# A change to a kernel

A Trainium2 kernel in raw Bass. Each change is traced through the code before it is run; then its result is given, and at the end why.

## The inputs

The reference program's inputs, by name, type and shape:

~~~text
x: float32 [32, 128, 128]
ctx_1024: float32 [32, 128, 128]
L0_xattn_Wq: float32 [128, 128]
L0_xattn_Wk: float32 [128, 128]
L0_xattn_Wv: float32 [128, 128]
L0_xattn_Wo: float32 [128, 128]
L0_xattn_bq: float32 [128]
L0_xattn_bk: float32 [128]
L0_xattn_bv: float32 [128]
L0_xattn_bo: float32 [128]
L0_ffn_gate_w: float32 [8, 128]
L0_ffn_w1: float32 [8, 512, 128]
L0_ffn_w2: float32 [8, 128, 512]
L1_xattn_Wq: float32 [128, 128]
L1_xattn_bq: float32 [128]
L1_xattn_Wk: float32 [128, 128]
L1_xattn_bk: float32 [128]
L1_xattn_Wv: float32 [128, 128]
L1_xattn_bv: float32 [128]
L1_xattn_Wo: float32 [128, 128]
L1_xattn_bo: float32 [128]
L1_ffn_Wr: float32 [8, 128]
L1_ffn_W1: float32 [8, 512, 128]
L1_ffn_b1: float32 [8, 512]
L1_ffn_W2: float32 [8, 128, 512]
L1_ffn_b2: float32 [8, 128]
L2_xattn_Wq1: float32 [16, 128, 8]
L2_xattn_Wk1: float32 [16, 128, 8]
L2_xattn_Wv1: float32 [16, 128, 8]
L2_xattn_bv1: float32 [16, 8]
L2_xattn_Wq2: float32 [16, 128, 8]
L2_xattn_Wk2: float32 [16, 128, 8]
L2_xattn_Wv2: float32 [16, 128, 8]
L2_xattn_bv2: float32 [16, 8]
L2_xattn_g1: float32 [128]
L2_xattn_be1: float32 [128]
L2_xattn_g2: float32 [128]
L2_xattn_be2: float32 [128]
L2_xattn_g3: float32 [128]
L2_xattn_be3: float32 [128]
L2_xattn_Wf1: float32 [128, 512]
L2_xattn_bf1: float32 [512]
L2_xattn_Wf2: float32 [512, 128]
L2_xattn_bf2: float32 [128]
L2_ffn_rW1: float32 [64, 128]
L2_ffn_rb1: float32 [64]
L2_ffn_ln_g: float32 [64]
L2_ffn_ln_b: float32 [64]
L2_ffn_rW2: float32 [8, 64]
L2_ffn_rb2: float32 [8]
L2_ffn_qW: float32 [8, 128, 128]
L2_ffn_qb: float32 [8, 128]
L2_ffn_kW: float32 [8, 128, 128]
L2_ffn_kb: float32 [8, 128]
L2_ffn_vW: float32 [8, 128, 128]
L2_ffn_vb: float32 [8, 128]
L2_ffn_oW: float32 [8, 128, 128]
L2_ffn_ob: float32 [8, 128]
L3_xattn_q_w: float32 [128, 128]
L3_xattn_q_b: float32 [128]
L3_xattn_k_w: float32 [128, 128]
L3_xattn_k_b: float32 [128]
L3_xattn_v_w: float32 [128, 128]
L3_xattn_v_b: float32 [128]
L3_xattn_o_w: float32 [128, 128]
L3_xattn_o_b: float32 [128]
L3_ffn_router_kernel_DE: float32 [128, 8]
L3_ffn_kernel_gating_EDF: float32 [8, 128, 256]
L3_ffn_kernel_up_EDF: float32 [8, 128, 256]
L3_ffn_kernel_down_EFD: float32 [8, 256, 128]
~~~

## The kernel

This version passes the check below. Parts that the changes do not touch are left out, as marked.

~~~python
from contextlib import ExitStack
import numpy as np
import concourse.bass as bass
from concourse import mybir
F32 = mybir.dt.float32
BF16 = mybir.dt.bfloat16
I32 = mybir.dt.int32
ALU = mybir.AluOpType
ACT = mybir.ActivationFunctionType
AX = mybir.AxisListType
P = 128
NSEQ = 32
NB = 2
STREAMS = 2
HALF = NSEQ // STREAMS
PAIRS = HALF // NB
NT = NB * P
H = 16
D = P // H
BANDS = 4
HB = H // BANDS
NE = 8
SCALE = float(D) ** -0.5
EPS = 1e-5
WINDOW = 64
NEG = -1e30
CH = 4
CH3 = 2
STEPS = 2 * NB + 4
HP = H // 2
HE = P // 2
EUNITS = HP * NB
REGION = HALF * P
TILES = (2 * HALF * P - NE) // P + NE
ZEROS = 512
CLEARINGS = 4
MOE_ROWS = -(-((NE - 1) * REGION + (TILES + 1) * P) // (CLEARINGS * ZEROS)) * CLEARINGS * ZEROS
MAX_TILES = REGION // P
BATCH = 4
# ... lines 40 to 46 stand in the diff
    "x_rest",
    "c_in",
    "ctx_kept",
    "ctx_in",
    "cleared",
    "ln_ready",
    "tail_ready",
    "var_ready",
    "rstd_ready",
    "split_ready",
    "keys_ready",
    "queries_ready",
    "r_ready",
    "router_in",
    "router_exp",
    "wts_ready",
    "slots_ready",
    "e_summed",
    "sent_ready",
    "pos_ready",
    "scattered",
    "plan_ready",
    "silu_ready",
    "gathered",
    "combined",
# ... lines 72 to 79 stand in the diff
        "L2v2", "L3q", "L3qs", "L3k", "L3ks", "L3v", "L3o"] + [f"E{m}{p}" for p in range(HP) for m in "qkvo"]
COLS = ["L0q", "L0k", "L1q", "L1k", "L3q", "L3qs", "L3k", "L3ks"] + [f"E{m}{p}" for p in range(HP) for m in "qk"] \
    + [f"f1{c}" for c in range(CH)] + ["g1", "be1", "g2", "be2"] + [f"{n}{i}" for n in ("L0q", "L1q") for i in range(HB)]
ROWS = ["L0v", "L0o", "L1v", "L1o", "L2v1", "L2v2", "L3v", "L3o", "g1", "be1", "g2", "be2", "g3", "be3",
        "bf2"]
ROUTERS = {0: 0, 1: 1, 3: 2}
class Counts:
    def __init__(self):
        self.n, self.seen = {}, {}
    def next(self, name, k=1):
        self.n[name] = self.n.get(name, 0) + k
        return self.n[name]
    def new(self, name, value):
        if value <= self.seen.get(name, 0):
            return False
        self.seen[name] = value
        return True
class Banks:
    def __init__(self):
        self.turn, self.uses, self.fills = {}, [0] * 8, {}
    def fill(self, ring, key):
        n = self.turn.get(ring, 0)
        self.turn[ring] = n + 1
        i = RINGS[ring][n % len(RINGS[ring])]
        self.uses[i] += 1
# ... lines 105 to 107 left out
def choose_order(streams):
    order, now, ready, last = [], 0.0, [HEAD_START * s for s in range(STREAMS)], [0.0] * STREAMS
    running = list(range(STREAMS))
    while running:
        at = [s for s in running if ready[s] <= now]
        s = min(at, key=lambda s: last[s]) if at else min(running, key=lambda s: ready[s])
# ... lines 114 to 131 left out
def build(nc, A, out, totals):
    with ExitStack() as ctx:
# ... lines 134 to 137 left out
        sem = {n: ctx.enter_context(nc.semaphore(n)) for n in SIGNALS}
        bank = [ctx.enter_context(nc.psum_tensor(f"bank{i}", [P, 512], F32)) for i in range(8)]
        banks = Banks()
        sent = [nc.dram_tensor(f"sent{s}", (MOE_ROWS, P), F32, kind="Internal").ap() for s in range(STREAMS)]
        answered = [nc.dram_tensor(f"answered{s}", (TILES * P, P), F32, kind="Internal").ap() for s in range(STREAMS)]
# ... lines 143 to 155 left out
        ident = sb("ident", [P, P])
# ... lines 157 to 176 left out
        qm, km = two("qm", [P, HB, NT]), two("km", [P, HB, NT], BF16)
        vaug = two("vaug", [P, NB, H, D + 1])
        mx = two("mx", [P, NB, H], BF16)
        ex = two("ex", [P, BANDS, HB, P])
        oT = [two(f"oT{b}_", [P, 512]) for b in range(NB)]
        rden = two("rden", [P, NB, H])
        att_tok, attT = two("att_tok", [P, NB, P]), two("attT", [P, NT])
        hid = two("hid", [P, 2, CH, NT])
        logit, top, lex, wts = (two(n, [P, NB, NE]) for n in ("logit", "top", "lex", "wts"))
        lmax, lsum = two("lmax", [P, NB]), two("lsum", [P, NB])
        cmp1 = [hh_tok[s][:, 0, :].rearrange("p (b e f) -> p b e f", b=NB, e=NE) for s in range(STREAMS)]
        cmp2 = [hh_tok[s][:, 1, :].rearrange("p (b e f) -> p b e f", b=NB, e=NE) for s in range(STREAMS)]
        picked = two("picked", [P, 2 * NB + 1, NE], BF16)
        count = two("count", [P, 2, 2 * NB + 1, NE])
        at_expert = two("at_expert", [P, 2 * NB, NE])
        pos, pos_f = two("pos", [P, PAIRS, 2 * NB], I32), two("pos_f", [P, PAIRS, 2 * NB])
        answer = two("answer", [P, PAIRS, 2 * NB], I32)
        shift = two("shift", [P, NE])
        slot_wts = two("slot_wts", [P, PAIRS, NB, 2])
        part = two("part", [P, NB, 2, NE])
        plan = two("plan", [P, PLANNED, 2], I32)
        used, begins = two("used", [P, NE]), two("begins", [P, NE])
        tile_f = two("tile_f", [P, 3, PLANNED])
        pos_cmp = [oT[0][s][:, 0:PAIRS * 2 * NB * NE].rearrange("p (j e) -> p j e", e=NE) for s in range(STREAMS)]
        plan_cmp = [oT[0][s][:, 0:PLANNED * NE].rearrange("p (t e) -> p t e", e=NE) for s in range(STREAMS)]
# ... lines 202 to 210 stand in the diff
        eq = [[qm[s][:, 0:2, :], qm[s][:, 2:4, :], qfs[s][:]] for s in range(STREAMS)]
        ek = [two(f"ek{i}_", [P, 2, NT]) for i in range(3)]
        ev = two("ev", [P, 2, NB, 2, HE + 1])
        slot_rows = [kf[s][:].bitcast(BF16).rearrange("p (s n) -> p s n", s=2) for s in range(STREAMS)]
        weighted = [oT[0][s][:].rearrange("p (u c) -> p u c", u=2) for s in range(STREAMS)]
        mixed = [oT[1][s][:].rearrange("p (i b f) -> p i b f", i=2, b=NB) for s in range(STREAMS)]
        mixedT = [hid[s][:].rearrange("p a c n -> p (a c) n") for s in range(STREAMS)]
        emax = two("emax", [P, 4, 4], BF16)
        slots, shares = two("slots", [P, NB, 2, NE]), two("shares", [P, NB, 2, NE])
        slots_wide = two("slots_wide", [P, NB, 2, P], BF16)
        eden, escale = two("eden", [P, 4]), two("escale", [P, 4, NE])
        exf = [ex[s][:].rearrange("p u i q -> p u (i q)") for s in range(STREAMS)]
        sg = exf
        r_tok = [exf[s][:, 0, 0:NB * HE].rearrange("p (b f) -> p b f", b=NB) for s in range(STREAMS)]
        rT = [attT[s][0:HE, :] for s in range(STREAMS)]
        wtsT = [attT[s][0:NE, :] for s in range(STREAMS)]
        def halves_bf16(ap):
            return ap.rearrange("p i n -> p (i n)").bitcast(BF16)[:, 1::2].rearrange("p (i n) -> p i n", i=2)
        ek_bf16 = [[halves_bf16(ek[i][s][:]) for i in range(3)] for s in range(STREAMS)]
        eq_bf16 = [[halves_bf16(eq[s][i]) for i in range(3)] for s in range(STREAMS)]
        loads = [(wproj, "wproj"), (router, "router"), (rw1, "rw1"), (rw2, "rw2"), (cols, "cols"), (rope, "rope"),
                 (ident, "ident"), (band, "band"), (ebias, "ebias"), (vbias, "vbias")]
        spread = [(rows, "rows"), (rrow, "rrow"), (rb2, "rb2"), (tri, "tri"), (region, "region"),
                  (tile_rows, "tile_rows"), (tile_no, "tile_no")]
        n_loads = len(loads) + len(spread) + 1
# ... lines 236 to 251 left out
        def chunk(c):
            return slice(c * P, (c + 1) * P)
# ... lines 254 to 256 left out
        def _(pe):
# ... lines 258 to 264 left out
            def open_bank(ring, *key):
                i, n = banks.fill(ring, key)
                if w.new(f"taken{i}", n - 1):
                    pe.wait_ge(sem[f"taken{i}"], n - 1)
                return bank[i]
            def filled(mm, *key):
                mm.then_inc(sem[f"filled{banks.fills[key][0]}"], 1)
            def taken(*key):
                i, n = banks.fills[key]
                if w.new(f"taken{i}", n):
                    pe.wait_ge(sem[f"taken{i}"], n)
            def stream(s):
                def turn(k, src, what, width=P):
                    ps = open_bank("g", *k, what)
                    for b in range(NB):
                        mm = nc.tensor.transpose(ps[0:width, seq(b)], src[:, b, :], ident[:])
                    filled(mm, *k, what)
                def turn_normed(k, idle, src=h_tok[s]):
# ... lines 283 to 286 left out
                    for b in range(NB):
                        mm = nc.tensor.transpose(ps[:, seq(b)], src[:, b, :], ident[:])
                    filled(mm, *k, "hT")
                def project(k, what, *products):
# ... lines 291 to 293 left out
                    filled(mm, *k, what)
                def by_token(k, what, weight, src, n, rows_=P):
# ... lines 296 to 299 left out
                    filled(mm, *k, what)
# ... lines 301 to 303 left out
                def tail_turn(t):
                    pe.wait_ge(sem[f"tail_ready{s}"], w.next(f"tail_ready{s}"))
                    turn(t, tail_tok[s], "tT")
                def tail_logits(t):
                    taken(*t, "tT")
                    by_token(t, "logits", router[:, ROUTERS[tail_layer(t[2])], :], attT[s], NE)
                def ranks(t):
# ... lines 311 to 317 left out
                    filled(mm, *t, "ranks")
                def attend(k, mask, rot=False, tail=None):
                    def band_rows(j):
                        return slice(32 * j, 32 * j + 32)
                    def scores(b, j):
# ... lines 323 to 326 left out
                        for i in range(2):
# ... lines 328 to 330 left out
                            if mask is None:
                                filled(mm, *k, "s", b, j + i)
                        if mask is not None:
                            for i in range(2):
                                filled(nc.tensor.matmul(ps[i][:], identb[:, 0, :], masks[:, 2 * mask, :].unsqueeze(1)
                                                        .to_broadcast([P, HB, P]), start=False, stop=True),
                                       *k, "s", b, j + i)
                    def scores_t(b):
# ... lines 339 to 343 left out
                        for j in range(BANDS):
                            nc.tensor.matmul(ps[j][:], kf[s][band_rows(j), seq(b)], qm[s][band_rows(j), :, seq(b)],
# ... lines 346 to 350 left out
                        for j in range(BANDS):
# ... lines 352 to 357 left out
                            filled(mm, *k, "sT", b, j)
                    def weigh(b):
                        ps = open_bank("g", *k, "o", b)
                        for j in range(BANDS):
                            taken(*k, "sT", b, j)
                            for i in range(HB):
                                mm = nc.tensor.matmul(ps[32 * i:32 * i + D + 1, j * P:(j + 1) * P],
                                                      vaug[s][:, b, HB * j + i, :], ex[s][:, j, i, :],
                                                      start=True, stop=True)
                        filled(mm, *k, "o", b)
                    def turn_sums(b):
                        taken(*k, "o", b)
                        ps = open_bank("g", *k, "oT", b)
                        for j in range(BANDS):
                            mm = nc.tensor.transpose(ps[:, j * P:(j + 1) * P], oT[b][s][:, j * P:(j + 1) * P], ident[:])
                        filled(mm, *k, "oT", b)
# ... lines 374 to 391 left out
                    yield "unit", 3.0 + 2 * more, 0.8
                    weigh(1)
                    yield "unit", 1.1, 0.9
                    turn_sums(1)
                    yield "unit", 0.45, 1.0
                def attention(k, mask, q, value_out, rot=False, tail=None, delay=0.3):
                    taken(*k, "hT")
                    project(k, "q", (q, hT[s]), *([(q + "s", hT[s])] if rot else []))
                    yield "q", 0.9 if rot else 0.45, 3.0 if rot else 2.0
                    yield from attend(k, mask, rot, tail)
                    taken(*k, "oT", NB - 1)
                    turn(k, att_tok[s], "attT")
                    yield "att", 0.25, 0.5
                    taken(*k, "attT")
                    by_token(k, "out", W(value_out), attT[s], P)
                    yield "out", 0.45, delay
                def last_tail(t):
                    tail_turn(t)
                    yield "tail turn", 0.25, 0.7
                    tail_logits(t)
                    yield "tail gate", 0.1, 3.0
                    ranks(t)
                    yield "tail ranks", 0.3, 0.0
                    yield "plan", 0.0, 14.0
                def mixture(k):
# ... lines 417 to 426 stand in the diff
                        taken(*k, "tT", t)
                        ps = open_bank("s1", *k, "h", t)
                        for c in range(CH):
                            mm = nc.tensor.matmul(ps[:, chunk(c)], expert[s][:, t % SLOTS, chunk(c)],
                                                  t_turned[s][:, t % 2, :], start=True, stop=True)
                        filled(mm, *k, "h", t)
                    def second(t):
                        taken(*k, "h", t)
                        ps = open_bank("s2", *k, "y", t)
                        for c in range(n_hid):
                            mm = nc.tensor.matmul(ps[:, 0:P], t_hid[s][:, t % 2, chunk(c)],
                                                  expert[s][:, t % SLOTS, 512 + c * P:512 + (c + 1) * P],
                                                  start=c == 0, stop=c == n_hid - 1)
                        filled(mm, *k, "y", t)
                    for n in range(TILES + 2):
                        if n < TILES:
                            turn_rows(n)
                        if 1 <= n <= TILES:
# ... lines 445 to 451 stand in the diff
                    def queries(p):
                        project(k, f"q{p}", (f"Eq{p}", hT[s]))
                    def values(p):
                        by_token(k, f"v{p}", W(f"Ev{p}"), hT[s], P)
                    def spread_slots():
                        ps = open_bank("g", *k, "slots")
                        for i in range(2):
                            for b in range(NB):
                                mm = nc.tensor.matmul(ps[:, i * NT + b * P:i * NT + (b + 1) * P],
                                                      slots_wide[s][:, b, i, :], identb[:, 0, :], start=True, stop=True)
                        filled(mm, *k, "slots")
                    def scores(u):
                        p, b = u // NB, u % NB
                        ps = open_bank("s1", *k, "s", u)
                        if b == 0:
                            taken(*k, f"k{p}")
                            taken(*k, f"q{p}")
                        for i in range(2):
                            mm = nc.tensor.matmul(ps[:, 2 * i * P:2 * (i + 1) * P], eq_bf16[s][p % 3][:, i, seq(b)],
                                                  ek_bf16[s][p % 3][:, :, seq(b)], start=True, stop=True)
                        filled(mm, *k, "s", u)
                    def scores_t(u):
                        p, b = u // NB, u % NB
                        ps = open_bank("s2", *k, "sT", u)
                        out_ = ps[:].rearrange("p (s i q) -> p s i q", s=2, i=2)
# ... lines 477 to 484 left out
                        filled(mm, *k, "sT", u)
                    def weigh(u):
# ... lines 487 to 491 left out
                        for i in range(4):
                            mm = nc.tensor.matmul(ps[:, i * (HE + 1):(i + 1) * (HE + 1)],
                                                  ex[s][:, u % 4, i, :], ev[s][:, p % 2, b, i % 2, :],
                                                  start=True, stop=True)
                        filled(mm, *k, "o", u)
# ... lines 497 to 544 left out
                    for b in range(NB):
# ... lines 546 to 550 left out
                        filled(mm, *k, "out", b)
# ... lines 552 to 583 left out
                for i in range(PAIRS):
# ... lines 585 to 609 left out
                    if w.new("ffn_weights_in", 32):
                        pe.wait_ge(sem["ffn_weights_in"], 32)
                    for c in range(0, CH, 2):
                        ps = open_bank("s1", *k, "h", c)
                        for j in range(2):
                            mm = nc.tensor.matmul(ps[:, j * NT:(j + 1) * NT], wf["wf1"][:, chunk(c + j)], hT[s][:],
                                                  start=True, stop=True)
                        filled(mm, *k, "h", c)
# ... lines 618 to 620 left out
                    for b in range(NB):
                        ps = open_bank("s2", *k, "y", b)
                        for c in range(CH):
                            mm = nc.tensor.matmul(ps[:, 0:P], hid[s][:, 0, c, seq(b)], wf["wf2"][:, chunk(c)],
                                                  start=c == 0, stop=c == CH - 1)
                        filled(mm, *k, "y", b)
# ... lines 627 to 645 left out
        def _(sp):
            w = Counts()
            for s in range(STREAMS):
                sp.dma_start(x_tok[s][:, 0:NB, :], x_dram[s, :, 0:NB, :]).then_inc(sem[f"x_first{s}"], 16)
                sp.dma_start(c_st[s][:], c_dram[s, 0]).then_inc(sem[f"c_in{s}"], 16)
            for dst, src in loads:
                sp.dma_start(dst[:], A[src]).then_inc(sem["weights_in"], 16)
            sp.dma_start(masks_f32, A["masks"]).then_inc(sem["weights_in"], 16)
            for dst, src in spread:
                sp.dma_start(dst[:], A[src].unsqueeze(0).to_broadcast(list(dst.shape))).then_inc(sem["weights_in"], 16)
            def clear(s, part):
                n = MOE_ROWS // ZEROS // CLEARINGS
                sp.dma_start(sent[s].rearrange("(p r) f -> p (r f)", p=P).rearrange("p (k n) -> p k n", n=ZEROS)
                             [:, part * n:(part + 1) * n, :], zeros[:].unsqueeze(1).to_broadcast([P, n, ZEROS]))\
                    .then_inc(sem[f"cleared{s}"], 16)
            sp.wait_ge(sem["consts_set"], CONSTS)
            for part in range(CLEARINGS):
                clear(0, part)
            for s in range(STREAMS):
                sp.dma_start(x_tok[s][:, NB:, :], x_dram[s, :, NB:, :]).then_inc(sem[f"x_rest{s}"], 16)
            for n in wf:
                sp.dma_start(wf[n][:], A[n]).then_inc(sem["ffn_weights_in"], 16)
            def taken(*key):
                i, n = banks.fills[key]
                if w.new(f"taken{i}", n):
                    sp.wait_ge(sem[f"taken{i}"], n)
            plan_regs = [[[sp.alloc_register(f"plan{s}_{i}_{n}") for n in range(2 * BATCH)] for i in range(2)]
                         for s in range(STREAMS)]
            def stream(s):
                def idle(*names):
                    yield from names
                def units():
                    yield from ["unit"] * STEPS
                def attention():
                    yield "q"
                    yield from units()
                    yield "att"
                    yield "out"
                def context(i, *last_use):
                    taken(*last_use, "v")
                    sp.dma_start(ctxT[s][:], ctx_kept[s][i]).then_inc(sem[f"ctx_in{s}"], 16)
                def mixture(k):
                    layer = k[2]
                    cols_ = MOE_COLS[layer]
                    sent_off = 16 * 2 * HALF * (sorted(MOE_COLS).index(layer) + 1)
                    def read_plan(t):
                        regs = plan_regs[s][t // BATCH % 2]
                        sp.load(regs, plan[s][0:1, t:t + BATCH, :].rearrange("p t i -> p (t i)"))
                        for n in range(BATCH):
                            at[t + n] = (sp.snap(regs[2 * n], min_val=0, max_val=MOE_ROWS - P),
                                         sp.snap(regs[2 * n + 1], min_val=0, max_val=(NE - 1) * P))
                    def load_expert(t):
# ... lines 698 to 727 stand in the diff
                    sp.dma_start(ctx_kept[s][i], ctxT[s][:]).then_inc(sem[f"ctx_kept{s}"], 16)
                    if i + 1 < PAIRS:
                        sp.dma_start(c_st[s][:], c_dram[s, i + 1]).then_inc(sem[f"c_in{s}"], 16)
                    if s == 0 and 1 <= i <= CLEARINGS:
                        clear(1, i - 1)
                    yield from idle("load", "kv", "turns")
                    yield from attention()
                sp.wait_ge(sem[f"ctx_kept{s}"], 16 * PAIRS)
                context(0, s, PAIRS - 1, "L0")
                yield from idle("tail turn", "tail gate", "tail ranks")
                yield from mixture((s, "M", 0))
                yield "gather"
                for i in range(PAIRS):
                    context((i + 1) % PAIRS, s, i, "L1")
                    yield from idle("kv", "turns")
                    yield from attention()
                yield from idle("tail turn", "tail gate", "tail ranks")
                yield from mixture((s, "M", 1))
                yield "gather"
                for i in range(PAIRS):
                    yield from idle("turns", "q")
                    yield from units()
                    yield from idle("kv", "turn", "q")
                    yield from units()
                    yield from idle("turn", "ffn", "ffn", "norm", "turn", "router", "router", "router", "gate", "slots",
# ... lines 753 to 761 left out
                for i in range(PAIRS):
                    sp.wait_ge(sem[f"combined{s}"], 2 * PAIRS + i + 1)
                    sp.dma_start(o_dram[s, i], x_tok[s][:, NB * i:NB * (i + 1), :]).then_inc(sem[f"stored{s}"], 16)
                    yield "last"
            follow([stream(s) for s in range(STREAMS)], order)
            for s in range(STREAMS):
                sp.wait_ge(sem[f"stored{s}"], 16 * PAIRS)
        @block.gpsimd
        def _(pool):
# ... lines 771 to 783 left out
            def stream(s):
# ... lines 785 to 788 left out
                def send(i, j):
                    if w.new(f"cleared{s}", 16 * CLEARINGS):
# ... lines 791 to 793 left out
                    nc.gpsimd.indirect_dma_start(
                        sent[s][:], bass.IndirectOffsetOnAxis(ap=pos[s][:, i, j:j + 1], axis=0),
                        tail_tok[s][:, j // 2, :], None).then_inc(sem[f"scattered{s}"], 16)
                def fetch(i, j, dst, arrived):
                    nc.gpsimd.indirect_dma_start(
                        dst[:, j // 2, j % 2, :], None, answered[s][:],
                        bass.IndirectOffsetOnAxis(ap=answer[s][:, i, j:j + 1], axis=0)).then_inc(sem[arrived], 16)
                def units(tail=None, coming=None, rooted=False, next_norm=False):
                    for n in range(STEPS):
                        if coming is not None and 1 <= n <= 2 * NB:
                            if n == 1:
                                pool.wait_ge(sem[f"combined{s}"], w.next(f"combined{s}"))
                            fetch(coming, n - 1, back[s], f"gathered{s}")
                        if next_norm and n == 2:
                            root()
                        if tail is not None and 4 <= n < 4 + 2 * NB:
                            send(tail, n - 4)
                        if rooted and n == STEPS - 1:
                            root()
                        yield "unit"
                def attention(tail=None, coming=None, next_norm=False):
                    yield "q"
                    yield from units(tail, coming, next_norm=next_norm)
                    yield "att"
                    root(1)
                    yield "out"
                def end():
                    yield "tail turn"
                    yield "tail gate"
                    for j in range(2 * NB):
                        send(PAIRS - 1, j)
                    yield "tail ranks"
# ... lines 826 to 833 stand in the diff
                    for n in range(3):
                        yield "router"
                    yield "gate"
                    yield "slots"
                    yield "queries"
                    for n in range(EUNITS + 4):
                        u = n - 3
                        if 0 <= u < EUNITS:
                            i, n_filled = banks.fills[(*k, "o", u)]
                            if w.new(f"taken{i}", n_filled):
                                pool.wait_ge(sem[f"taken{i}"], n_filled)
                            nc.gpsimd.tensor_tensor(mixed[s][:, u // NB % 2, u % NB, :], weighted[s][:, u % 2, 0:P],
                                                    weighted[s][:, u % 2, P:2 * P], ALU.add)\
                                .then_inc(sem[f"e_summed{s}"], 1)
                        yield "gated unit"
                    root()
                    yield "out"
                for i in range(PAIRS):
                    yield "load"
                    if i == 0:
                        root()
                    yield "kv"
                    yield "turns"
                    yield from attention(i - 1 if i else None, next_norm=i + 1 < PAIRS)
                yield from end()
# ... lines 859 to 894 left out
                for i in range(PAIRS):
                    if i >= 4:
                        pool.wait_ge(sem[f"combined{s}"], 2 * PAIRS + i - 3)
                    for j in range(2 * NB):
                        fetch(i, j, last_back[s][:, i % 4], f"last_in{s}_{i % 4}")
# ... lines 900 to 902 left out
        def _(act):
# ... lines 904 to 906 left out
            def take(*key):
                i, n = banks.fills[key]
                if w.new(f"filled{i}", n):
                    act.wait_ge(sem[f"filled{i}"], n)
# ... lines 911 to 913 left out
            def stream(s):
# ... lines 915 to 930 left out
                def queries(k, name, bias, rot=False, keys_too=False):
# ... lines 932 to 939 left out
                    for h in range(HB):
                        if bias:
                            ins = nc.scalar.activation(qm[s][:, h, :], ps[:, 0:NT], ACT.Identity, bias=col(f"{name}{h}"),
                                                       scale=band[:, h:h + 1])
                        else:
                            ins = nc.scalar.activation(qm[s][:, h, :], ps[:, 0:NT], ACT.Copy, scale=band[:, h:h + 1])
                    give(ins, *k, "q")
                def exp(i, last_read, *key):
# ... lines 948 to 950 left out
                    give(nc.scalar.activation(ex[s][:, i], ps[:].rearrange("p (i q) -> p i q", i=4),
# ... lines 952 to 982 left out
                def last_tail(t):
                    evacuate(attT[s][:], *t, "tT")
# ... lines 985 to 991 left out
                def mixture(k):
                    layer = k[2]
                    for n in range(TILES + 2):
                        if n < TILES:
                            evacuate(t_turned[s][:, n % 2, :], *k, "tT", n)
                        if 1 <= n <= TILES:
                            t = n - 1
                            ps = take(*k, "h", t)
                            to = t_hid[s][:, t % 2, :]
                            if layer == 0:
                                give(nc.scalar.activation(to, ps[:], ACT.Relu), *k, "h", t)
                            elif layer == 1:
                                for c in range(CH):
                                    at = 512 + CH * P + c
                                    ins = nc.scalar.activation(to[:, chunk(c)], ps[:, chunk(c)], ACT.Gelu,
                                                               bias=expert[s][:, t % SLOTS, at:at + 1])
                                give(ins, *k, "h", t)
                            else:
                                if t >= 2:
                                    i, m = banks.fills[(*k, "h", t - 2)]
                                    if w.new(f"taken{i}", m):
# ... lines 1013 to 1059 left out
                for i in range(PAIRS):
                    tail = (s, i - 1, "A") if i else None
                    if w.new(f"ctx_kept{s}", 16 * i):
# ... lines 1063 to 1069 left out
                    if tail is not None:
                        evacuate(attT[s][:], *tail, "tT")
# ... lines 1072 to 1076 left out
                for i in range(PAIRS):
# ... lines 1078 to 1081 left out
                    if tail is not None:
                        evacuate(attT[s][:], *tail, "tT")
# ... lines 1084 to 1089 left out
                for i in range(PAIRS):
# ... lines 1091 to 1093 left out
                    if tail is not None:
                        evacuate(attT[s][:], *tail, "tT")
# ... lines 1096 to 1135 left out
        def _(dve):
# ... lines 1137 to 1139 left out
                nc.vector.memset(bank[i][:], 0.0).then_inc(sem["consts_set"], 1)
            nc.vector.tensor_copy(masks[:], masks_f32[:, 0:4, :]).then_inc(sem["consts_set"], 1)
            nc.vector.tensor_copy(countb[:, 0, :], masks_f32[:, 4, :]).then_inc(sem["consts_set"], 1)
            nc.vector.tensor_copy(identb[:, 0, :], ident[:]).then_inc(sem["consts_set"], 1)
            nc.vector.tensor_scalar(identb[:, 1, :], ident[:], -1.0, None, ALU.mult).then_inc(sem["consts_set"], 1)
            nc.vector.memset(pad[:], 0.0).then_inc(sem["consts_set"], 1)
            dve.wait_ge(sem["consts_set"], CONSTS)
            dve.wait_ge(sem["bias_made"], 1)
            nc.vector.tensor_tensor(ebias[:], ebias[:], bank[6][0:NE, 0:P], ALU.add).then_inc(sem["bias_in"], 1)
            def settle(ins):
                ins.then_inc(sem["dve_step"], 1)
                dve.wait_ge(sem["dve_step"], w.next("dve_step"))
            def take(*key):
                i, n = banks.fills[key]
                if w.new(f"filled{i}", n):
                    dve.wait_ge(sem[f"filled{i}"], n)
                return bank[i]
            def give(ins, *key):
                ins.then_inc(sem[f"taken{banks.fills[key][0]}"], 1)
            def taken(*key):
                i, n = banks.fills[key]
                if w.new(f"taken{i}", n):
                    dve.wait_ge(sem[f"taken{i}"], n)
            def settle_given(ins, *key):
                give(ins, *key)
# ... lines 1165 to 1171 stand in the diff
                    return nc.vector.bn_stats(stats[s][:, b, :], src[:, b, :])
                def norm(src, which=0):
                    for b in range(NB):
                        ins = stat(src, b)
                    norm_of_stats(ins, which)
                def norm_of_stats(ins, which=0):
                    settle(ins)
                    nc.vector.memset(pad[:], 0.0)
                    for b in range(NB):
                        ins = nc.vector.bn_aggr(mv[s][:, which, b, :], stats[s][:, b, :])
                    settle(ins)
                    nc.vector.tensor_scalar(vare[s][:, which, :], mv[s][:, which, :, 1], EPS, None, ALU.add)\
                        .then_inc(sem[f"var_ready{s}"], 1)
                def normed(src, dst, gain=None, shift=None, relu=False, which=0):
                    dve.wait_ge(sem[f"rstd_ready{s}"], w.next(f"rstd_ready{s}"))
                    for b in range(NB):
                        ins = nc.vector.tensor_scalar(dst[:, b, :], src[:, b, :], mv[s][:, which, b, 0:1],
                                                      rstd[s][:, which, b:b + 1], ALU.subtract, ALU.mult)
                    if gain is not None:
                        settle(ins)
                        settle(nc.vector.tensor_tensor(dst[:], dst[:], gain, ALU.mult))
                        ins = nc.vector.tensor_tensor(dst[:], dst[:], shift, ALU.add)
                        if relu:
                            settle(ins)
                            ins = nc.vector.tensor_scalar(dst[:], dst[:], 0.0, None, ALU.max)
# ... lines 1197 to 1209 left out
                def tail_turned(t):
                    nonlocal sent_before
                    if w.new(f"scattered{s}", sent_before):
                        dve.wait_ge(sem[f"scattered{s}"], sent_before)
                    sent_before += 16 * 2 * NB
                    normed(rows_of(t[1]), tail_tok[s], which=1).then_inc(sem[f"tail_ready{s}"], 1)
# ... lines 1216 to 1229 left out
                def combine(i, src, arrived):
                    x = rows_of(i)
# ... lines 1232 to 1340 left out
                def come(pair):
                    phase, i = pair
                    if phase == "A":
                        if w.new(f"x_rest{s}", 16):
# ... lines 1345 to 1347 left out
                    norm(rows_of(i))
                def attend(k, tail=None, coming=None, rot=False, done=None):
# ... lines 1350 to 1362 left out
                    if rot:
                        split(qm, qf).then_inc(sem[f"split_ready{s}"], 1)
# ... lines 1365 to 1381 left out
                    if done is not None:
                        done(0)
# ... lines 1384 to 1403 left out
                    norm(x, 1)
                    yield "out"
                def last_tail(t):
                    tail_turned(t)
                    yield "tail turn"
                    gates_in(t)
                    if t[2] == "C":
                        gates_again()
                    yield "tail gate"
                    tail_rows(t)
                    dve.wait_ge(sem[f"pos_ready{s}"], PAIRS * ("ABC".index(t[2]) + 1))
                    make_plan()
                    find_answers()
                    tail_shares(t)
                    yield "tail ranks"
                    yield "plan"
                def mixture(k):
                    layer = k[2]
                    for n in range(TILES + 2):
                        if layer == 3 and 1 <= n <= TILES:
                            t = n - 1
                            ps = take(*k, "h", t)
                            dve.wait_ge(sem[f"silu_ready{s}"], w.next(f"silu_ready{s}"))
                            give(nc.vector.tensor_tensor(t_hid[s][:, t % 2, 0:CH3 * P], ps[:, CH3 * P:2 * CH3 * P],
                                                         sg[s][:, t % 2, 0:CH3 * P], ALU.mult), *k, "h", t)
# ... lines 1429 to 1439 stand in the diff
                            else:
                                ins = nc.vector.tensor_copy(to, ps[:, 0:P])
                            give(ins, *k, "y", t)
                        yield "tile"
                def gated_attention(k, x):
                    nonlocal gated_before
                    summed = gated_before
                    gated_before += EUNITS
                    def queries(p):
                        ps = take(*k, f"q{p}")
                        give(nc.vector.scalar_tensor_tensor(
                            eq[s][p % 3], ps[:, 0:NT].unsqueeze(1).to_broadcast([P, 2, NT]), col(f"Eq{p}"),
                            slot_rows[s], ALU.add, ALU.mult), *k, f"q{p}")
                    def maximum(u):
                        ps = take(*k, "s", u)
                        give(nc.vector.tensor_reduce(emax[s][:, u % 4, :], ps[:].rearrange("p (i k) -> p i k", i=4),
                                                     AX.X, ALU.max), *k, "s", u)
                    def weighted_sums(u):
                        o = take(*k, "o", u)[:, 0:4 * (HE + 1)].rearrange("p (i c) -> p i c", i=4)
                        settle(nc.vector.reciprocal(eden[s][:], o[:, :, HE]))
                        settle(nc.vector.tensor_tensor(
                            escale[s][:].rearrange("p (s i) e -> p s i e", s=2),
                            eden[s][:].rearrange("p (s i) -> p s i", s=2).unsqueeze(3).to_broadcast([P, 2, 2, NE]),
                            shares[s][:, u % NB].unsqueeze(2).to_broadcast([P, 2, 2, NE]), ALU.mult))
                        if w.new(f"e_summed{s}", summed + u - 1):
# ... lines 1465 to 1503 left out
                for i in range(PAIRS):
                    x = rows_of(i)
# ... lines 1506 to 1524 left out
                for i in range(PAIRS):
                    x = rows_of(i)
# ... lines 1527 to 1546 left out
                for i in range(PAIRS):
                    x = rows_of(i)
# ... lines 1549 to 1561 left out
                    yield from attend(k, tail, done=residual)
# ... lines 1563 to 1574 left out
                    yield from attend(k, done=residual)
# ... lines 1576 to 1611 left out
                for i in range(PAIRS):
                    combine(i, last_back[s][:, i % 4], f"last_in{s}_{i % 4}")
                    yield "last"
            follow([stream(s) for s in range(STREAMS)], order)
    return {f"filled{i}": n for i, n in enumerate(banks.uses)}
def totals_of(counted):
    return counted
def laid_out(i):
# ... lines 1620 to 1679 left out
    a["ident"] = one
# ... lines 1681 to 1695 left out
def kernel(**inputs):
# ... lines 1697 to 1705 left out
    _, totals = program({})
# ... lines 1707 to 1710 left out
~~~

## The check

Each version is built for the chip and then run in the instruction-level simulator with its race detector on. The run must end, and the outputs must be finite and agree with the reference within bounds. A version can fail by a data race, a semaphore race, a deadlock, NaN or inf, wrong values, a read of memory that it has not written, or a refusal by the build. The simulator fills memory that was never written with NaN and refuses most reads of bytes that still belong to an earlier tile.

## Change 1, to the kernel above

~~~diff
--- before.py
+++ after.py
@@ -40,7 +40,11 @@
 PLANNED = -(-TILES // BATCH) * BATCH
 MOE_COLS = {0: 512 + CH * P, 1: 512 + CH * P + CH + P, 3: 3 * CH3 * P}
 SLOTS = 4
+ROW_SLOTS = 8
+ROWS_AHEAD = 6
+OUT_SLOTS = 4
 HEAD_START = 100.0
+LAST_WAIT = 80.0
 RINGS = {"t": (0, 1, 2, 3), "s1": (0, 1), "s2": (2, 3), "g": (4, 5, 6, 7)}
 STREAM_SIGNALS = [
     "x_first",
@@ -72,8 +76,9 @@
     "stored"]
 SIGNALS = [f"{n}{s}" for n in STREAM_SIGNALS for s in range(STREAMS)] \
     + [f"{n}{i}" for n in ("filled", "taken") for i in range(8)] \
-    + [f"{n}{s}_{i}" for n in ("rows_in", "expert_in", "last_in") for s in range(STREAMS) for i in range(SLOTS)] \
-    + [f"rows_out{s}_{i}" for s in range(STREAMS) for i in range(2)] \
+    + [f"{n}{s}_{i}" for n in ("expert_in", "last_in") for s in range(STREAMS) for i in range(SLOTS)] \
+    + [f"rows_in{s}_{i}" for s in range(STREAMS) for i in range(ROW_SLOTS)] \
+    + [f"rows_out{s}_{i}" for s in range(STREAMS) for i in range(OUT_SLOTS)] \
     + ["weights_in", "ffn_weights_in", "consts_set", "bias_made", "bias_in", "dve_step"]
 CONSTS = 26
 PROJ = ["L0q", "L0k", "L0v", "L0o", "L1q", "L1k", "L1v", "L1o", "L2q1", "L2k1", "L2v1", "L2q2", "L2k2",
@@ -202,9 +207,9 @@
         used_cmp = [oT[0][s][:, 0:NE * MAX_TILES].rearrange("p (e t) -> p e t", e=NE) for s in range(STREAMS)]
         expert = two("expert", [P, SLOTS, max(MOE_COLS.values())])
         back = two("back", [P, NB, 2, P])
-        t_rows = [qm[s][:, 0:2, :].rearrange("p a (i f) -> p (a i) f", f=P) for s in range(STREAMS)]
+        t_rows = [ex[s][:, 2:4].rearrange("p u i f -> p (u i) f") for s in range(STREAMS)]
         t_turned = [qm[s][:, 2, :].rearrange("p (i f) -> p i f", f=P) for s in range(STREAMS)]
-        t_out = [qm[s][:, 3, :].rearrange("p (i f) -> p i f", f=P) for s in range(STREAMS)]
+        t_out = [qm[s][:, 0:2, :].rearrange("p a (i f) -> p (a i) f", f=P) for s in range(STREAMS)]
         t_hid = [hid[s][:, :, 0:2, :].rearrange("p a c n -> p a (c n)") for s in range(STREAMS)]
         last_back = [hid[s][:].rearrange("p a c n -> p (a c n)").rearrange("p (r b i f) -> p r b i f", b=NB, i=2, f=P)
                      for s in range(STREAMS)]
@@ -417,10 +422,10 @@
                     layer = k[2]
                     n_hid = CH3 if layer == 3 else CH
                     def turn_rows(t):
-                        i = f"rows_in{s}_{t % SLOTS}"
+                        i = f"rows_in{s}_{t % ROW_SLOTS}"
                         pe.wait_ge(sem[i], w.next(i, 16))
                         ps = open_bank("g", *k, "tT", t)
-                        filled(nc.tensor.transpose(ps[:, 0:P], t_rows[s][:, t % SLOTS, :], ident[:]), *k, "tT", t)
+                        filled(nc.tensor.transpose(ps[:, 0:P], t_rows[s][:, t % ROW_SLOTS, :], ident[:]), *k, "tT", t)
                     def first(t):
                         i = f"expert_in{s}_{t % SLOTS}"
                         pe.wait_ge(sem[i], w.next(i, 16))
@@ -445,7 +450,8 @@
                             first(n - 1)
                         if n >= 2:
                             second(n - 2)
-                        yield "tile", 1.05 + 0.24 * n_hid, 0.3
+                        done = layer == 3 and n == TILES + 1
+                        yield "tile", 1.05 + 0.24 * n_hid, LAST_WAIT if done and s == 0 else 0.3
                 def gated_attention(k):
                     def keys(p):
                         project(k, f"k{p}", (f"Ek{p}", hT[s]))
@@ -698,30 +704,32 @@
                         sp.dma_start(expert[s][:, t % SLOTS, 0:cols_], A[f"moe{layer}"][bass.ds(at[t][1], P), :])\
                             .then_inc(sem[f"expert_in{s}_{t % SLOTS}"], 16)
                     def load_rows(t):
-                        sp.dma_start(t_rows[s][:, t % SLOTS, :], sent[s][bass.ds(at[t][0], P), :])\
-                            .then_inc(sem[f"rows_in{s}_{t % SLOTS}"], 16)
+                        sp.dma_start(t_rows[s][:, t % ROW_SLOTS, :], sent[s][bass.ds(at[t][0], P), :])\
+                            .then_inc(sem[f"rows_in{s}_{t % ROW_SLOTS}"], 16)
                     def store_rows(t):
-                        sp.dma_start(answered[s][chunk(t), :], t_out[s][:, t % 2, :])\
-                            .then_inc(sem[f"rows_out{s}_{t % 2}"], 16)
+                        sp.dma_start(answered[s][chunk(t), :], t_out[s][:, t % OUT_SLOTS, :])\
+                            .then_inc(sem[f"rows_out{s}_{t % OUT_SLOTS}"], 16)
                     at = {}
                     sp.wait_ge(sem[f"plan_ready{s}"], w.next(f"plan_ready{s}"))
                     read_plan(0)
                     for t in range(2):
                         load_expert(t)
                     sp.wait_ge(sem[f"scattered{s}"], sent_off)
-                    for t in range(2):
+                    read_plan(BATCH)
+                    for t in range(ROWS_AHEAD):
                         load_rows(t)
                     yield "plan"
                     for n in range(TILES + 2):
                         if n >= 2:
                             taken(*k, "y", n - 2)
                         if n + 2 < TILES:
-                            if (n + 2) % BATCH == 0:
-                                read_plan(n + 2)
                             load_expert(n + 2)
-                            load_rows(n + 2)
                         if n >= 2:
                             store_rows(n - 2)
+                        if n + ROWS_AHEAD < TILES:
+                            if (n + ROWS_AHEAD) % BATCH == 0:
+                                read_plan(n + ROWS_AHEAD)
+                            load_rows(n + ROWS_AHEAD)
                         yield "tile"
                 for i in range(PAIRS):
                     taken(s, i, "ctxT")
@@ -826,8 +834,8 @@
                     yield "plan"
                     for n in range(TILES + 2):
                         yield "tile"
-                    for i in range(2):
-                        rows_of = (TILES + 1 - i) // 2
+                    for i in range(OUT_SLOTS):
+                        rows_of = (TILES + OUT_SLOTS - 1 - i) // OUT_SLOTS
                         pool.wait_ge(sem[f"rows_out{s}_{i}"], w.next(f"rows_out{s}_{i}", 16 * rows_of))
                 def gated_attention(k):
                     root()
@@ -1165,7 +1173,7 @@
                 taken(*key)
             def stream(s):
                 h, hh = h_tok[s], hh_tok[s]
-                gated_before, sent_before, stores = 0, 0, [0, 0]
+                gated_before, sent_before, stores = 0, 0, [0] * OUT_SLOTS
                 def rows_of(i):
                     return x_tok[s][:, NB * i:NB * (i + 1), :]
                 def stat(src, b):
@@ -1429,11 +1437,11 @@
                         if n >= 2:
                             t = n - 2
                             ps = take(*k, "y", t)
-                            i = f"rows_out{s}_{t % 2}"
-                            if w.new(i, stores[t % 2]):
-                                dve.wait_ge(sem[i], stores[t % 2])
-                            stores[t % 2] += 16
-                            to = t_out[s][:, t % 2, :]
+                            i = f"rows_out{s}_{t % OUT_SLOTS}"
+                            if w.new(i, stores[t % OUT_SLOTS]):
+                                dve.wait_ge(sem[i], stores[t % OUT_SLOTS])
+                            stores[t % OUT_SLOTS] += 16
+                            to = t_out[s][:, t % OUT_SLOTS, :]
                             if layer == 1:
                                 at = 512 + CH * P + CH
                                 ins = nc.vector.tensor_tensor(to, ps[:, 0:P], expert[s][:, t % SLOTS, at:at + P], ALU.add)
~~~

### Trace

1. The hunks, in order.
 - Constants `ROW_SLOTS = 8`, `ROWS_AHEAD = 6`, `OUT_SLOTS = 4`, `LAST_WAIT = 80.0`.
 - `SIGNALS`: `rows_in` gets 8 per stream and `rows_out` gets 4 per stream.
 - `t_rows` moves from `qm[:, 0:2]` to `ex[:, 2:4]`; `t_out` moves from `qm[:, 3]` to `qm[:, 0:2]`.
 - PE `turn_rows`: slot and semaphore taken modulo 8.
 - PE `mixture` yield: a delay of 80 for stream 0 after the last tile of layer 3.
 - SP: rows loaded six ahead, `read_plan(BATCH)` up front, stores modulo 4, loads of rows after the store.
 - Pool `end`: waits on four `rows_out` semaphores.
 - DVE: `stores` has four entries; `t_out` is indexed modulo 4.

2. Semaphores. The per-stream list has 27 names (`x_first`, 25 from `x_rest` to `combined`, `stored`), so 54. Added to these: 16 filled/taken, 16 for `expert_in`/`last_in`, 16 for `rows_in`, 8 for `rows_out`, 6 others. The sum is 116, against 104 before. The Trainium skill's overview gives 256 per NeuronCore, of which some are reserved; the growth fits.

3. Shapes. `ex` is [P, 4, 4, 128]; `ex[:, 2:4]` with "p u i f -> p (u i) f" gives [P, 8, 128], exactly eight slots. `qm` is [P, 4, 256]; `qm[:, 0:2, :]` split by f=128 gives [P, 4, 128], four slots. `t_turned` stays in `qm[:, 2]`, so it is disjoint from `t_out`. `qm` and `ex` are both declared by `two` without a dtype, so the DMA from `sent` and the transpose against `ident` see the same dtype as before. No allocation grows.

4. Does anything else of the mixture live in `ex[:, 2:4]`? `sg = exf`, and DVE reads `sg[s][:, t % 2, 0:CH3 * P]`, which is rows 0 and 1. The ACT line that writes `sg` is left out; its reader uses only rows 0 and 1. `r_tok` is row 0. `t_hid` is in `hid`. DVE work that may follow `plan_ready` (`find_answers`, `tail_shares`) has its printed scratch in `oT[0]` and in tensors outside `ex`. No printed alias meets rows 2 and 3.

5. Who used `ex` before the first loads? PE `weigh` of the last attention reads it. SP loads rows only after `sp.wait_ge(sem[f"plan_ready{s}"], ...)` and the `scattered` wait for all of `2 * HALF` DMAs of that layer. The last pair's scatter sends `tail_tok`, normalised from `rows_of(t[1])`, which depends on the attention output, hence on the evacuated sums, hence on `weigh(1)`. For layer 3 the gated `weigh` precedes its "out" and the tail likewise. The loads are ordered after every reader.

6. Slot reuse of `t_rows`. TILES = 4088 // 128 + 8 = 39. Up front tiles 0..5 go to slots 0..5. At n=0 tile 6 and at n=1 tile 7 go to slots 6 and 7, which are fresh. At n=2 SP does `taken(*k, "y", 0)`, then loads tile 8 into slot 0. `y` of tile 0 follows `h` of tile 0, which follows the transpose of slot 0, so the read is over. At n=20 tile 26 takes slot 2, last held by tile 18 = n-2, covered by the wait on y 18. At n=32 tile 38 takes slot 6, last held by tile 30, covered by y 30. The loop stops there: 6 + 33 = 39 loads.

7. `rows_in` counts. Tile t and tile t+8 share a semaphore, and the second is issued only after PE consumed the first. PE waits 16 more at each use. Slots 0..6 take five tiles and slot 7 takes four, on both sides, so the counts carry correctly into the next layer. The skill's DMA page warns against two in-flight DMAs on one semaphore; none share one here.

8. Are plan registers overwritten while needed? Sets alternate by `t // BATCH % 2`. Tiles 0..3 are in set 0, tiles 4..7 in set 1. At n=2 the order is `load_expert(4)` (set 1), store, then `read_plan(8)` into set 0; `load_expert(3)` went out at n=1. At n=6 `load_expert(8)` uses set 0, then `read_plan(12)` overwrites set 1, whose last expert load was tile 7 at n=5. At n=30 `read_plan(36)` reads entries 36..39, and PLANNED = 40. Keys exist before each use: row tile 6 at n=0 comes from `read_plan(BATCH)`. The allocated registers are unchanged in number, though snapped values now live about four tiles longer. How many registers the builder has for that is not shown.

9. Stale `plan`? `read_plan(BATCH)` follows `plan_ready`, like `read_plan(0)`, and all later reads come earlier in the loop than before. `make_plan` of the next layer runs a whole phase later.

10. `t_out` reuse. At t=0..3 of layer 0 `stores` is 0 and no wait occurs. At t=4 DVE waits for `rows_out{s}_0` ≥ 16, which is the store of tile 0, issued by SP at its n=2 after `taken y 0`. DVE writes tile 4 at n=6, so no cycle arises. At t=38, slot 2, DVE waits for all nine previous stores of slot 2. At the next layer's t=0 it waits for 160, all ten.

11. Pool totals. `(39 + 3 - i) // 4` gives 10, 10, 10, 9, which sum to 39. Tiles with t % 4 == 3 run 3..35, which is nine. All answers have landed before `fetch`.

12. Who next writes `qm[:, 0:2]` after the stores read it? ACT `queries` of the next phase, fed from hT of pair 0, which includes the combined answers. Those come from `fetch` DMAs issued after pool's four waits. Thus even the store of tile 38 has completed before ACT writes. Before the first DVE write of `t_out`, the last readers of `qm[:, 0:2]` are PE scores, which the tail and plan chain of step 5 already follows. So both ends are closed.

13. Who next writes `ex` after the mixture? ACT `exp`. ACT has itself executed `evacuate(t_turned..., "tT", n)` for all 39 tiles, each after the `filled` count of the transpose that read `t_rows`. The transposes waited for the DMAs, so reads and DMA writes are both behind ACT.

14. `sent` in DRAM. Six loads instead of two go out early, but after the full `scattered` wait. The next layer's scatters follow complete loads, since every load was consumed before its answers were combined.

15. `LAST_WAIT`. It changes only the order that `choose_order` produces. Printed streams follow that one `order`, and bank uses are recorded by PE as it fills. Could SP wait in a step for something that DVE issues in a later step? In "last", SP waits for `combined` of i, and DVE runs `combine(i)` in the same step; pool's wait for `2 * PAIRS + i - 3` looks four back. Stretching the gap between stream 0's last tile and its "last" steps only lets stream 1 run between. The lines of `follow` are left out, but each stream's own sequence is unchanged.

16. Weighing. No ordering gap was found. The riskiest new access is the DMA of rows into `ex[:, 2:4]` six tiles ahead; `taken(*k, "y", n - 2)` closes the reuse, and the `scattered` wait closes the entry. What remains is register pressure from longer-lived snapped values and the unprinted uses of `ex`. The forecast is that the version passes.

Verdict before the run: it passes the check (chance of passing: 90 in 100).

### Result

The version passed the check.

## Why change 1 passed

A near version deadlocked:

~~~text
DeadlockException: Deadlock detected!
simulate(): machine quiescent with 20 timeline(s) still parked — deadlock:
  core 0 I-2233: parked on SemWait { wait: SyncWait { sync_type: semaphore, id: 190, ant_name: Some("rows_in0_4"), wait_mode: sem_ge_imm, wait_value: Some(16), wait_reg: None }, receive_overhead_ns: 29 }
  core 0 I-25981: parked on SemWait { wait: SyncWait { sync_type: semaphore, id: 117, ant_name: Some("var_ready1"), wait_mode: sem_ge_imm, wait_value: Some(12), wait_reg: None }, receive_overhead_ns: 35 }
[cut]
~~~

From that version to this one (the hunks that bear on the fault; 5 others are left out):

~~~diff
--- before.py
+++ after.py
@@ -705,9 +705,9 @@
                             .then_inc(sem[f"expert_in{s}_{t % SLOTS}"], 16)
                     def load_rows(t):
-                        sp.dma_start(t_rows[s][:, t % SLOTS, :], sent[s][bass.ds(at[t][0], P), :])\
-                            .then_inc(sem[f"rows_in{s}_{t % SLOTS}"], 16)
+                        sp.dma_start(t_rows[s][:, t % ROW_SLOTS, :], sent[s][bass.ds(at[t][0], P), :])\
+                            .then_inc(sem[f"rows_in{s}_{t % ROW_SLOTS}"], 16)
                     def store_rows(t):
-                        sp.dma_start(answered[s][chunk(t), :], t_out[s][:, t % 2, :])\
-                            .then_inc(sem[f"rows_out{s}_{t % 2}"], 16)
+                        sp.dma_start(answered[s][chunk(t), :], t_out[s][:, t % OUT_SLOTS, :])\
+                            .then_inc(sem[f"rows_out{s}_{t % OUT_SLOTS}"], 16)
                     at = {}
                     sp.wait_ge(sem[f"plan_ready{s}"], w.next(f"plan_ready{s}"))
~~~

The place most easily broken is the pairing of row-load increments with PE's waits. PE's `turn_rows` waits on `rows_in{s}_{t % ROW_SLOTS}` and reads `t_rows[s][:, t % ROW_SLOTS, :]`. SP's `load_rows` now writes and signals with the same `t % ROW_SLOTS`.

In the near version PE had moved to eight slots, but SP still used `t % SLOTS`, that is four. Tiles 0 to 3 agree under both. Tile 4 was loaded into slot 0 and raised `rows_in0_0`, while PE waited on `rows_in0_4` for 16, its first use. No SP line there could raise `rows_in0_4`, so PE parked, as the message says. The wait on `var_ready1` for 12 is likely downstream of that stall.

The rule comes from the code: where the consumer waits directly for the producer, both must name the same semaphore for one tile.

Reuse with eight slots is kept safe by `taken(*k, "y", n - 2)` before `load_rows(n + ROWS_AHEAD)`. Tile n+6 takes the slot of tile n-2, whose transpose precedes its `y`. The plan registers hold: at n=2 set 0 is reloaded after expert 3 went out, and at n=6 set 1 after expert 7.

The trace in hindsight. The forecast was right. Steps 6 and 7 decided it: slot reuse is closed by `y` of tile n-2, and the `rows_in` counts agree on both sides, five tiles for slots 0 to 6 and four for slot 7. Step 7 covers the very pairing that the near version broke, though it does not quote SP's increment. Recounted and right: 116 semaphores against 104, 39 tiles, 33 loads in the loop, stores of 10, 10, 10 and 9. Steps 4 and 15 rested partly on left-out lines (the ACT writer of `sg`, `follow`), and step 8 left the register supply open. The build and the simulator settle these for this check; nothing was run on a chip.

To carry over. When a ring of DMA buffers is deepened, check that the issuer and the consumer use the same modulus for both slot and semaphore, starting at the first tile where the old and new moduli differ. Then check that the wait before each load covers the tile that last held the slot.
